# A change to a kernel

A Trainium2 kernel in raw Bass. Each change is traced through the code before it is run; then its result is given, and at the end why.

## The inputs

From the reference program:

~~~python
kernel_name = 'mk_macaron_d1_jaxref_r8_d86179'
_drawn_inputs = setup_inputs
def setup_inputs(seed: int=0):
    np.random.seed(seed)
    _w = jnp.asarray
    def _L0_attn_setup():
        import jax, jax.numpy as jnp
        import numpy as np
        import math
        D_MODEL, D_C, D_R, NH = (128, 128, 32, 16)
        HD = D_MODEL // NH
        B, T = (2, 256)
        def _rope_tables(T, d_R):
            inv_freq = 1.0 / 10000.0 ** (jnp.arange(0, d_R, 2, dtype=jnp.float32) / d_R)
            t = jnp.arange(T, dtype=jnp.float32)
            freqs = jnp.outer(t, inv_freq)
            return (jnp.cos(freqs), jnp.sin(freqs))
        def _rotary_apply(x, cos, sin):
            d = x.shape[-1]
            x1, x2 = (x[..., :d // 2], x[..., d // 2:])
            return jnp.concatenate([x1 * cos - x2 * sin, x2 * cos + x1 * sin], axis=-1)
        key = jax.random.key(seed)
        ks = jax.random.split(key, 8)
        s = lambda fan_in: 1.0 / math.sqrt(fan_in)
        return {'x': jax.random.normal(ks[0], (B, T, D_MODEL), jnp.float32), 'W_kv_down': jax.random.normal(ks[1], (D_MODEL, D_C), jnp.float32) * s(D_MODEL), 'W_k_up': jax.random.normal(ks[2], (D_C, D_MODEL), jnp.float32) * s(D_C), 'W_v_up': jax.random.normal(ks[3], (D_C, D_MODEL), jnp.float32) * s(D_C), 'W_q': jax.random.normal(ks[4], (D_MODEL, D_MODEL), jnp.float32) * s(D_MODEL), 'W_q_rope': jax.random.normal(ks[5], (D_MODEL, D_R), jnp.float32) * s(D_MODEL), 'W_k_rope': jax.random.normal(ks[6], (D_C, D_R), jnp.float32) * s(D_C), 'W_o': jax.random.normal(ks[7], (D_MODEL, D_MODEL), jnp.float32) * s(D_MODEL)}
    _L0_attn_in = _L0_attn_setup()
    def _L0_ffn_setup():
        import jax, jax.numpy as jnp
        import numpy as np
        TOP_K = 8
        NUM_EXPERTS = 32
        CAPACITY = 128
        key = jax.random.key(seed)
        k1, k2, k3, k4 = jax.random.split(key, 4)
        B, S, H, E, F = (2, 128, 128, NUM_EXPERTS, 96)
        return {'hidden_states': jax.random.normal(k1, (B, S, H), dtype=jnp.float32), 'gate_weight': jax.random.normal(k2, (E, H), dtype=jnp.float32) * 0.02, 'gate_up_proj': jax.random.normal(k3, (E, 2 * F, H), dtype=jnp.float32) * 0.02, 'down_proj': jax.random.normal(k4, (E, H, F), dtype=jnp.float32) * 0.02}
    _L0_ffn_in = _L0_ffn_setup()
    _d = {'L0_attn_x': _L0_attn_in['x'], 'L0_attn_W_kv_down': _L0_attn_in['W_kv_down'], 'L0_attn_W_k_up': _L0_attn_in['W_k_up'], 'L0_attn_W_v_up': _L0_attn_in['W_v_up'], 'L0_attn_W_q': _L0_attn_in['W_q'], 'L0_attn_W_q_rope': _L0_attn_in['W_q_rope'], 'L0_attn_W_k_rope': _L0_attn_in['W_k_rope'], 'L0_attn_W_o': _L0_attn_in['W_o'], 'L0_ffn_gate_weight': _L0_ffn_in['gate_weight'], 'L0_ffn_gate_up_proj': _L0_ffn_in['gate_up_proj'], 'L0_ffn_down_proj': _L0_ffn_in['down_proj']}
    _x0 = _d['L0_attn_x']
    _d['L0_attn_x'] = jax.random.normal(jax.random.fold_in(jax.random.key(seed), 1), (2, 1024, 128), dtype=_x0.dtype)
    del _x0
    return _d
def setup_inputs(seed=0):
    import zlib
    import numpy as np
    out = dict(_drawn_inputs(seed))
    spreads = {}
    factors = {'L0_ffn_gate_weight': 8.0, 'L0_ffn_gate_up_proj': 8.0, 'L0_ffn_down_proj': 8.0}
    for name, (base, spread) in spreads.items():
        noise = np.random.default_rng([zlib.crc32(name.encode()), seed]).standard_normal(out[name].shape)
        drawn = base * np.exp(spread * noise) if base else spread * noise
        out[name] = jnp.asarray(drawn.astype(out[name].dtype))
    for name, factor in factors.items():
        out[name] = (out[name] * factor).astype(out[name].dtype)
    return out
~~~

## The kernel

This version passes the check below. Parts that the changes do not touch are left out, as marked.

~~~python
from contextlib import ExitStack
import numpy as np
import concourse.bass as bass
from concourse import mybir
F32 = mybir.dt.float32
F32R = mybir.dt.float32r
BF16 = mybir.dt.bfloat16
ALU = mybir.AluOpType
ACT = mybir.ActivationFunctionType
AX = mybir.AxisListType
P = 128
B, T, D = 2, 1024, 128
N = B * T
NT = N // P
TB = T // P
NH, HD, DR = 16, 8, 32
E, F, TOPK, CAP = 32, 96, 8, 128
CE = 4
NCH = E // CE
BANK = 512
NPAIR = NH // 2
# ... lines 22 to 27 left out
UNROUTED = 4096.0
MASKED = -1e30
LOWEST = -3e38
TAKEN = -1e38
NG = 4
TG = NT // NG
LEAST = CAP * E // TOPK // P + 1
NEAR = (LEAST + 1) * P
RING = 2
# ... lines 37 to 39 left out
STEPS = [(0, 0), (0, 1), (1, 0), (0, 2), (1, 1), (0, 3), (1, 2), (1, 3), (1, 7), (1, 6), (1, 5), (1, 4)]
# ... lines 41 to 43 left out
NS = len(STEPS)
# ... lines 45 to 49 left out
        nq = BANK // w if BANK % w == 0 else 1
        UNITS += [(jt, o, w, q, nq) for q in range(0, 4, nq)]
EARLYU = sum(1 for u in UNITS if u[0] < BANK // P)
NU = len(UNITS)
# ... lines 54 to 59 stand in the diff
    return m if m < TURNED else m + 1
def unit_at(s):
    return s if s < TURNED else s - 1
SHARE = [4, 3, 4, 3, 4, 3, 4, 4, 3, 3, 3, 0]
LASTU = max(n for n in range(NS) if SHARE[n])
LATE = OPENS[1]
TH = BANK // P
# ... lines 67 to 73 stand in the diff
NOPES = [(0, 0), (1, 0), (0, 2), (1, 2), (0, 1), (1, 1), (0, 3), (1, 3)]
ASM = [(side, c, h) for side in range(2) for h in range(2) for c in range(N // BANK)]
ASMBANK = ((2, 3, 4, 5), (0, 6, 7, 2), (3, 4, 5, 1), (0, 6, 7, 2))
NB = 6
# ... lines 78 to 80 left out
def build(nc, x_in, w_kv_down, w_k_up, w_v_up, w_q, w_q_rope, w_k_rope, w_o,
# ... lines 82 to 87 left out
    def flat(a):
        return a.rearrange("p a b -> p (a b)")
# ... lines 90 to 93 left out
    with ctx:
        guT_d = nc.dram_tensor("guT_d", [NCH, P, CE * 2 * F], F32).ap()
        dnT_d = nc.dram_tensor("dnT_d", [NCH, F, CE * D], F32).ap()
        kn_d = nc.dram_tensor("kn_d", [2, NH * HD, N], F32).ap()
        qn_d = nc.dram_tensor("qn_d", [2, NH * HD, N], F32).ap()
        x = sb("x", [P, NT, D])
        xn = sb("xn", [P, NT, D])
        xnT = sb("xnT", [D, N])
        sq = sb("sq", [P, 4, P])
        ident = sq[:, 0, :]
# ... lines 104 to 109 left out
        gate_n = sb("gate_n", [E, D])
        gateT = sb("gateT", [D, E])
# ... lines 112 to 119 left out
        wat = sb("wat", [P, 5, D])
# ... lines 121 to 130 left out
        dns = [sb(f"dns{p}", [F, CE, D]) for p in range(RING)]
# ... lines 132 to 134 left out
        xp = sb("xp", [P, NT, 3, D], BF16, moe)
        rem = [sb(f"rem{g}", [P, TG, D], F32, moe) for g in range(NG)]
        lg = sb("lg", [P, NT, E], F32, moe)
# ... lines 138 to 142 left out
        rep = sb("rep", [P, NT, E], F32, moe)
        maskb = sb("maskb", [P, NT, E], BF16, moe)
# ... lines 145 to 195 left out
        attn = xn
        ps = ctx.enter_context(nc.psum_tensor("ps", [P, 8, BANK], F32))
# ... lines 198 to 205 left out
        stat_done, moments, var_ready, sd_ready, rstd_ready, xn_ready = (
            sem(n) for n in ("stat_done", "moments", "var_ready", "sd_ready", "rstd_ready", "xn_ready"))
        turned, xnT_ready, logits_done = sem("turned"), sem("xnT_ready"), sem("logits_done")
        part0, rem1, part1, split_done = sem("part0"), sem("rem1"), sem("part1"), sem("split_done")
        lg_copied, soft, exp_done, weigh_step, pr_ready, info_step, info_ready, top8, replaced, routed, unrouted = (
            sem(n) for n in ("lg_copied", "soft", "exp_done", "weigh_step", "pr_ready", "info_step", "info_ready", "top8", "replaced",
# ... lines 212 to 220 left out
        placed, combined, y_closed, yT_ready, y_turned, added = (
            sem(n) for n in ("placed", "combined", "y_closed", "yT_ready", "y_turned", "added"))
# ... lines 223 to 238 left out
        scores_done, probs_ready, pv_done, oS_ready, o_turned, oden_ready, attn_ready, wo_done, out_s = (
            sem(n) for n in ("scores_done", "probs_ready", "pv_done", "oS_ready", "o_turned", "oden_ready", "attn_ready",
# ... lines 241 to 247 left out
        def _(e):
# ... lines 249 to 256 left out
            def store_weights(c):
                e.wait_ge(w_copied, 2 * c + 4)
                e.dma_start(guT_d[c], flat3(gus[c][:, :, :, :])).then_inc(w_stored, 16)
                e.dma_start(dnT_d[c], flat(dns[c][:, :, :])).then_inc(w_stored, 16)
# ... lines 261 to 265 left out
            for n, w in enumerate((w_kv_down, w_k_up, w_v_up, w_q, w_o)):
                e.dma_start(wat[:, n, :], w).then_inc(watt_in, 16)
# ... lines 268 to 274 left out
            e.wait_ge(added, NG + RING)
# ... lines 276 to 279 left out
            def store_nope(u):
# ... lines 281 to 284 left out
                for r, src in enumerate(parts):
                    e.dma_start(dst[r, :, piece(c)], raw(src[:, :])).then_inc(nope_stored[u], 16)
# ... lines 287 to 290 left out
            def stage_pair(pair, p, part):
                for h in range(2):
                    rows = bass.ds((pair * 2 + h) * HD, HD)
                    cols = slice(part * B * BANK, (part + 1) * B * BANK)
# ... lines 295 to 299 left out
            def pair_step(pair, p, half):
                stage_shift(pair + 1, 1 - p, 0)
                e.wait_ge(scores_done, pair * 2 * NS + 2 * EARLY + 2)
                stage_pair(pair + RING, p, 0)
                stage_shift(pair + 1, 1 - p, 1)
                e.wait_ge(scores_done, (pair + 1) * 2 * NS)
# ... lines 306 to 314 left out
            ring_loop(e, pair_step, 0, NPAIR - RING - 1)
            for j in range(HALFQ):
                stage_shift(NPAIR - 1, 1, j)
            e.wait_ge(added, 2 * NG + RING)
            for c in range(RING, NCH):
                e.dma_start(flat3(gus[c][:, :, :, :]), guT_d[c]).then_inc(w_back[c - RING], 16)
                e.dma_start(flat(dns[c][:, :, :]), dnT_d[c]).then_inc(w_back[c - RING], 16)
            for i, g in enumerate(YORDER):
                b, r = g * TG // TB, g * TG % TB
                e.wait_ge(added, 2 * NG + i + 1 + RING)
# ... lines 325 to 327 left out
        def _(e):
# ... lines 329 to 335 left out
            e.sem_inc(attn_ready, 2)
# ... lines 337 to 346 left out
            e.wait_ge(consts_in, 32)
            e.tensor_copy(beforeb[:, :], sq[:, 1, :]).then_inc(bf_consts, 1)
            def split(k):
                for q in range(2):
# ... lines 351 to 357 stand in the diff
                    e.tensor_tensor(xp[:, t, 2, :], rem[g][:, :, :], xp[:, t, 1, :], ALU.subtract).then_inc(split_done, 1)
            e.wait_ge(iota_in, 16)
            e.tensor_copy(iotab[:, :], iota_s[:, 0:P]).then_inc(bf_consts, 1)
            split(0)
            e.tensor_copy(identb[:, :], sq[:, 0, :]).then_inc(bf_consts, 1)
            e.tensor_copy(maskQ, sq[:, 3, :]).then_inc(bf_consts, 1)
            e.tensor_scalar(minus[:, :], ident, -1.0, None, ALU.mult).then_inc(table_const, 1)
# ... lines 365 to 375 left out
            e.wait_ge(xn_ready, 2 * NT)
# ... lines 377 to 384 left out
            def stage_values(pair, p):
                e.wait_ge(pv_done, NS * (pair + 1))
                e.tensor_copy(Vst[p][:, :, :, 0:HD], V[:, :, bass.ds(pair * 2, 2), :]).then_inc(vst_ready, 1)
            def causal(pair, p):
                for n in DIAG:
                    j, kt = STEPS[n]
                    lo = kt * P - j * BANK
                    for b in range(B):
                        e.wait_ge(probs_ready, pair * 2 * NS + 2 * n + b + 1 + RING)
                        block = probs[n % RING][:, 2 * b:2 * b + 2, lo:lo + P]
                        e.affine_select(block, block, [[0, 2], [1, P]], ALU.is_ge, zero, base=0, channel_multiplier=-1).then_inc(masked, 1)
                    if n == DIAG[2] and pair + 1 < NPAIR:
                        stage_values(pair + 1, 1 - p)
            for k, (side, c, h) in enumerate(ASM):
                if h == 0:
# ... lines 400 to 405 left out
                    for to in range(2):
                        e.tensor_copy(st[1][to][0:ROPE3, piece(c)], st[0][0][0:ROPE3, piece(c)]).then_inc(rope_copied, 1)
# ... lines 408 to 410 left out
            for pair in range(NPAIR):
                causal(pair, pair % RING)
            e.wait_ge(vst_ready, NPAIR)
            e.wait_ge(wo_done, 1)
            split(1)
        @blk.scalar
        def _(e):
# ... lines 418 to 421 left out
            e.sem_inc(xnT_ready, RING)
# ... lines 423 to 426 left out
            def root(m, i):
                g = ORDER[m][i]
                t = slice(g * TG, (g + 1) * TG)
# ... lines 430 to 438 stand in the diff
                    if after and g >= 1:
# ... lines 440 to 452 stand in the diff
            def info_high(k):
                e.wait_ge(pr_ready, k + 1)
                e.activation(info[:, 2, :, :], pr[:, :, :], ACT.Copy).then_inc(info_step, 1)
            def info_mid(k):
                e.wait_ge(info_step, 3 * k + 2)
                e.activation(info[:, 3, :, :], wr[:, :, :], ACT.Copy).then_inc(info_step, 1)
            def experts(k):
                def gather_out(c, p):
                    e.wait_ge(gathered, k * NCH + c + 1)
                    e.wait_ge(gu_done, k * NCH + c + 1)
                    e.activation(flat(bufT[p][:, :, :]), ps[:, 0, :], ACT.Copy).then_inc(bufT_ready, 1)
                def step(c, p, h=0, first=False, last=False):
                    e.wait_ge(gu_done, k * NCH + c + 1 + RING)
                    e.wait_ge(silu_step, 2 * (k * NCH + c) + 1)
                    e.activation(flat(th[:, :, :]), ps[0:F, 1, :], ACT.Tanh, scale=0.5).then_inc(th_ready, 1)
                    if first and k == 0:
                        copy_weights(6)
                    if not last:
# ... lines 471 to 474 left out
                    for q in range(CE):
                        ins = e.activation(eoh[p][:, q, :], ps[:, 1, q * D:(q + 1) * D], ACT.Copy, scale=wslot[p][:, q:q + 1])
# ... lines 477 to 484 left out
                step(NCH - 1, 1, last=True)
                for i, j in enumerate(YORDER):
# ... lines 487 to 490 left out
                    e.activation(yT[:, j * BANK:(j + 1) * BANK], ps[:, 4 + j, :], ACT.Copy).then_inc(yT_ready, 1)
            def copy_weights(c):
                e.wait_ge(gu_turned, c + 1)
                e.activation(gus[c][:, :, :, :].rearrange("p (g e) s f -> p g (e s f)", g=2), ps[:, 4:6, 0:CE * F], ACT.Copy).then_inc(w_copied, 1)
                e.wait_ge(w_turned, c + 1)
                e.activation(flat(dns[c][:, :, :]), ps[0:F, 6, :], ACT.Copy).then_inc(w_copied, 1)
            root(0, 0)
            e.wait_ge(gate_turned, 1)
            e.activation(gateT[:, :], ps[:, 2, 0:E], ACT.Copy).then_inc(gate_copied, 1)
            root(0, 1)
            turned_out(0, 0)
            root(0, 2)
            first_part(0, 0)
            turned_out(0, 1)
            root(0, 3)
            copy_logits(0, 0)
            table_for(ACT.Exp)
            first_part(0, 1)
            copy_weights(0)
            turned_out(0, 2)
# ... lines 511 to 525 left out
            for c in range(NC):
                rows = slice(c * DR, (c + 1) * DR)
                e.activation(stacked[rows, :], sq[rows, 0, rows], ACT.Copy).then_inc(units_stacked, 1)
            for g in range(NG):
                root(1, g)
            e.wait_ge(w_stored, 32 * (NCH - RING))
            def compressed(i):
                c = YORDER[i]
                e.wait_ge(ckv_done, i + 1)
                e.activation(ckvT[:, c * BANK:(c + 1) * BANK], ps[:, 2 + i % RING, :], ACT.Copy).then_inc(ckvT_ready, 1)
            transposed(1, after=compressed)
            def low_high(side):
                e.wait_ge(low_done, side + 1)
                e.activation(lh[side][:, :], ps[:, side, :], ACT.Copy).then_inc(lowh_ready, 1)
            def rope_high(side):
                e.wait_ge(rsum_ready, side + 1)
                e.activation(rh[side][:, :], ra[side][:, :], ACT.Copy).then_inc(hi_ready, 1)
            def assembled(k):
                side, c, h = ASM[k]
                e.wait_ge(asm_done, k + 1)
                e.activation((Qst, Kst)[side][0][h][0:ROWS, piece(c)], ps[0:ROWS, ASMBANK[k // NC][c], :], ACT.Copy).then_inc(asm_act, 1)
            def nope_high(u):
# ... lines 548 to 550 left out
                e.activation(nh[u % NB][:, :], ps[:, u % NC, :], ACT.Copy).then_inc(nh_ready, 1)
            def nope_low(u):
                e.wait_ge(rest_done, u + 1)
                e.activation(nl[u % NB][:, :], ps[:, u % NC, :], ACT.Copy).then_inc(nl_ready, 1)
# ... lines 555 to 567 left out
            for g in range(NG):
                e.wait_ge(v_done, g + 1)
                e.activation(V[:, TG * g:TG * (g + 1), :, :].rearrange("p a b c -> p (a b c)"), ps[:, g, :], ACT.Copy).then_inc(v_ready, 1)
            def copy_values(pair, j):
                e.wait_ge(pv_done, (pair + 2) * NS + CLOSES[j] + 1)
                e.wait_ge(o_turned, pair * 2 + j + 1)
                e.activation(oS[j][:, :], ps[:, 4 + j, :], ACT.Copy).then_inc(oS_ready, 1)
            def pair_step(pair, p, half, first=False):
                for n, (j, kt) in enumerate(STEPS):
                    lo = max(0, kt * P - j * BANK)
                    for b in range(B):
                        e.wait_ge(scores_done, pair * 2 * NS + 2 * n + b + 1)
                        if b == 0:
                            e.wait_ge(pv_done, (pair + 2) * NS + n + 1 - RING)
                        e.activation(probs[n % RING][:, 2 * b:2 * b + 2, lo:BANK], ps[:, 2 * b:2 * b + 2, lo:BANK],
                                     ACT.Exp, scale=SCALE).then_inc(probs_ready, 1)
                    if n == 0 and not first:
                        copy_values(pair - 1, 1)
                    if n == CLOSES[0] + 2:
                        copy_values(pair, 0)
# ... lines 588 to 608 stand in the diff
            first_part(1, 3)
            copy_logits(1, 3)
            exps(1)
            info_high(1)
# ... lines 613 to 615 left out
        def _(e):
            e.sem_inc(added, RING)
            def tiles(g):
                return range(g * TG, (g + 1) * TG)
            def group(g):
                return slice(g * TG, (g + 1) * TG)
# ... lines 622 to 628 stand in the diff
                e.tensor_tensor(x[:, group(g), :], x[:, group(g), :], ps[:, bank, :].rearrange("p (t d) -> p t d", d=D), ALU.add).then_inc(added, 1)
            def stat(m, i):
                if m == 0:
                    e.wait_ge(x_in_s[i], 16)
                else:
                    e.wait_ge(added, NG * (m - 1) + i + 1 + RING)
                for t in tiles(ORDER[m][i]):
                    e.bn_stats(stats[:, t, :], x[:, t, :]).then_inc(stat_done, 1)
            def moment(m, i):
                e.wait_ge(stat_done, NT * m + TG * (i + 1))
                for t in tiles(ORDER[m][i]):
                    e.bn_aggr(mv[:, t, :], stats[:, t, :]).then_inc(moments, 1)
            def variance(m, i):
                t = group(ORDER[m][i])
                e.wait_ge(moments, NT * m + TG * (i + 1))
                e.tensor_scalar(var[:, t], mv[:, t, 1], EPS, None, ALU.add).then_inc(var_ready, 1)
            def norm(m, i):
                g = ORDER[m][i]
                e.wait_ge(sd_ready, m * NG + i + 1)
                e.reciprocal(rstd[:, group(g)], sd[:, group(g)]).then_inc(rstd_ready, 1)
                e.wait_ge(rstd_ready, m * NG + i + 1)
                if m >= 1:
                    e.wait_ge(split_done, NG)
# ... lines 652 to 677 stand in the diff
            def active(k):
                a0 = 3 * k
                e.tensor_reduce(least[:, TG:NT], pos_of(k, 1, NG)[0:1], AX.X, ALU.min).then_inc(act_step, 1)
                e.wait_ge(act_step, a0 + 1)
                e.tensor_scalar(least[:, TG:NT], least[:, TG:NT], float(CAP), None, ALU.is_lt).then_inc(act_step, 1)
                e.wait_ge(act_step, a0 + 2)
                e.tensor_reduce(nactf[:, :], least[:, TG:NT], AX.X, ALU.add).then_inc(act_step, 1)
                e.wait_ge(act_step, a0 + 3)
                e.tensor_scalar(nact[:, :], nactf[:, :], float(TG), float(LEAST), ALU.add, ALU.max).then_inc(nact_ready, 1)
            def below_best(k):
                e.wait_ge(top8, (k + 1) * NT)
                e.tensor_tensor(ze[:, :, 0:E], lg[:, :, :], t8[:, :, 0:1].broadcast_to([P, NT, E]), ALU.subtract).then_inc(soft, 1)
                e.tensor_tensor(ze[:, :, E:E + TOPK], t8[:, :, :], t8[:, :, 0:1].broadcast_to([P, NT, TOPK]), ALU.subtract).then_inc(soft, 1)
            def weights(k):
                e.wait_ge(exp_done, k + 1)
                e.tensor_reduce(den[:, :], ze[:, :, E:E + TOPK], AX.X, ALU.add).then_inc(weigh_step, 1)
# ... lines 694 to 696 left out
                e.scalar_tensor_tensor(out=pr[:, :, :], in0=ze[:, :, 0:E], scalar=0.25, in1=wide_of(rden[:, :]), op0=ALU.mult, op1=ALU.mult).then_inc(pr_ready, 1)
            def weight_rest(k):
                e.wait_ge(info_step, 3 * k + 1)
                e.tensor_tensor(wr[:, :, :], pr[:, :, :], info[:, 2, :, :], ALU.subtract).then_inc(info_step, 1)
            def weight_last(k):
                e.wait_ge(info_step, 3 * k + 3)
                e.wait_ge(info_const, 2 * (k + 1))
                e.tensor_tensor(info[:, 4, :, :], wr[:, :, :], info[:, 3, :, :], ALU.subtract).then_inc(info_ready, 1)
# ... lines 705 to 710 left out
            def still_hots(c, p, first=0, last=STILL):
                for t in range(first, last):
                    hot(c, p, t).then_inc(still_ready, 1)
            def more_hots(c, p, n):
# ... lines 715 to 733 stand in the diff
                    e.wait_ge(bf_consts, 2)
                masked_positions(k, 0, 1)
                e.wait_ge(posm_ready, 2 * k + 1)
                still_hots(0, 0)
# ... lines 738 to 741 left out
            def experts(k):
                e.wait_ge(nact_ready, k + 1)
                n = e.value_load(nact[0:1, 0:1], min_val=LEAST, max_val=NT)
                def slots(c, p):
# ... lines 746 to 750 left out
                    e.scalar_tensor_tensor(out=tok[p][:, :], in0=idx[:, :, 1], scalar=float(P), in1=idx[:, :, 0],
                                           op0=ALU.mult, op1=ALU.add).then_inc(slot_step, 1)
                    e.tensor_tensor(wtmp[:, :], idx[:, :, 2], idx[:, :, 3], ALU.add).then_inc(slot_step, 1)
                    e.wait_ge(slot_step, 2 * u + 2)
                    e.tensor_tensor(wslot[p][:, :], wtmp[:, :], idx[:, :, 4], ALU.add).then_inc(slots_ready, 1)
# ... lines 756 to 766 left out
                def step(c, p):
                    u = k * NCH + c
                    last = c == NCH - 1
                    if last:
# ... lines 771 to 773 left out
                    e.scalar_tensor_tensor(out=flat(ga[:, :, :]), in0=flat(th[:, :, :]), scalar=1.0, in1=ps[0:F, 1, :],
                                           op0=ALU.add, op1=ALU.mult).then_inc(silu_step, 1)
                    e.wait_ge(silu_step, 2 * u + 2)
                    e.tensor_tensor(flat(hT[:, :, :]), flat(ga[:, :, :]), ps[0:F, 2, :], ALU.mult).then_inc(silu_step, 1)
                    if last:
# ... lines 779 to 784 left out
                    if not last:
                        slots(c + 1, 1 - p)
                    e.wait_ge(eoh_ready, u + 1)
                    for q in range(CE):
                        ins = e.scalar_tensor_tensor(out=eol[p][:, q, :], in0=ps[:, 1, q * D:(q + 1) * D], scalar=wslot[p][:, q:q + 1],
                                                     in1=eoh[p][:, q, :], op0=ALU.mult, op1=ALU.subtract)
# ... lines 791 to 804 left out
            def front(m):
                stat(m, 0)
                stat(m, 1)
                moment(m, 0)
                variance(m, 0)
                stat(m, 2)
                moment(m, 1)
                variance(m, 1)
                norm(m, 0)
                stat(m, 3)
                moment(m, 2)
                variance(m, 2)
                norm(m, 1)
                moment(m, 3)
                variance(m, 3)
                norm(m, 2)
# ... lines 821 to 835 left out
            def rotate(side):
                e.wait_ge(rope_done, side + 1)
                e.tensor_tensor(ra[side][:, :], ps[:, 4 + 2 * side, :], cs[:, 0, :], ALU.mult).then_inc(ra_ready, 1)
                if side:
                    e.wait_ge(rsum_ready, side)
                e.tensor_tensor(rb[:, :], ps[:, 5 + 2 * side, :], cs[:, 1, :], ALU.mult).then_inc(rb_ready, 1)
                e.wait_ge(ra_ready, side + 1)
                e.wait_ge(rb_ready, side + 1)
                e.tensor_tensor(ra[side][:, :], ra[side][:, :], rb[:, :], ALU.add).then_inc(rsum_ready, 1)
            def rope_low(side):
                e.wait_ge(hi_ready, side + 1)
                e.tensor_tensor(rl[side][:, :], ra[side][:, :], rh[side][:, :], ALU.subtract).then_inc(lo_ready, 1)
            def low_rest(side):
                e.wait_ge(lowh_ready, side + 1)
                e.tensor_tensor(ll[side][:, :], ps[:, side, :], lh[side][:, :], ALU.subtract).then_inc(lowl_ready, 1)
# ... lines 851 to 862 left out
            def maxima(pair, first, last, banks=RING):
                for m in range(first, last):
# ... lines 865 to 868 left out
                    to = mxh[0 if jt < TH else 1 + o // BANK][:, q:q + nq, jt % TH]
                    e.wait_ge(mscores_done, pair * NU + m + 1)
                    if nq == 1 and o + w == (jt + 1) * P:
                        if pair * NU + m >= RING:
                            e.wait_ge(mx_ready, pair * NU + m + 1)
                        e.tensor_tensor_reduce(summed[m % RING][:, 0:w], s, maskf[:, BANK - w:BANK], 1.0, LOWEST,
                                               ALU.add, ALU.max, to).then_inc(mx_ready, 1)
                    else:
                        e.tensor_reduce(to, s.rearrange("p (q k) -> p q k", k=w), AX.X, ALU.max).then_inc(mx_ready, 1)
            def shift(pair, j):
# ... lines 879 to 881 left out
                e.tensor_scalar(shf[j][:, :], ps[0:4 * TH, 7 - j, 0:P], -1.0, None, ALU.mult).then_inc(shf_ready, 1)
# ... lines 883 to 885 left out
            def normalise(pair, j):
# ... lines 887 to 889 left out
                e.wait_ge(attn_ready, u + 2)
                e.reciprocal(ord_[:, :, :], o[:, :, :, HD]).then_inc(oden_ready, 1)
                e.wait_ge(oden_ready, u + 1)
                for b in range(B):
                    dst = attn[:, b * TB + 4 * j:b * TB + 4 * j + 4, pair * 2 * HD:(pair + 1) * 2 * HD].rearrange("p t (h c) -> p t h c", h=2)
                    ins = e.tensor_tensor(dst, o[:, :, 2 * b:2 * b + 2, 0:HD],
                                          ord_[:, :, 2 * b:2 * b + 2].unsqueeze(3).broadcast_to([P, 4, 2, HD]), ALU.mult)
                ins.then_inc(attn_ready, 1)
            def attend(pair, first=False, last=False):
                if not last:
                    maxima(pair + 1, 0, BEFORE[1])
                if not first:
# ... lines 902 to 907 stand in the diff
                    normalise(pair, 0)
                    maxima(pair + 1, turned_at, NU)
                    join(pair + 1)
                    shift(pair + 1, 1)
            e.wait_ge(mask_const, 2)
            maxima(0, 0, NU, banks=4)
            join(0)
            shift(0, 1)
# ... lines 916 to 924 stand in the diff
                add(2, g)
        @blk.tensor
        def _(e):
# ... lines 928 to 932 left out
            e.sem_inc(pv_done, 2 * NS)
            e.sem_inc(oS_ready, 2)
            e.sem_inc(o_turned, 2)
            def idle_work(bank, times):
# ... lines 937 to 949 stand in the diff
                    turn(n, g, src)
                    if after and g >= 1:
# ... lines 952 to 964 stand in the diff
                idle_work(4, idle)
                e.wait_ge(nat_in[c % WRING], 32 * (c // WRING + 1))
                for q in range(2 * CE):
                    ins = e.transpose(ps[:, 4 + q // CE, (q % CE) * F:(q % CE + 1) * F], wgn[c % WRING][:, q, :], ident[0:F, 0:F])
                ins.then_inc(gu_turned, 1)
                e.wait_ge(w_copied, 2 * c + 2)
# ... lines 971 to 978 stand in the diff
                    e.matmul(ps[:, own, 0:TG * E], beforeb[:, :], flat(maskb[:, 0:TG, :]), start=True, stop=False, skip_group_check=True)
                    for t in range(TG - 1):
                        ins = e.matmul(ps[:, own, (t + 1) * E:TG * E].rearrange("p (t e) -> p t e", e=E), onesb[:, :],
                                       maskb[:, t:t + 1, :].broadcast_to([P, TG - 1 - t, E]), start=False, stop=t == TG - 2, skip_group_check=True)
                    ins.then_inc(pos_done, 1)
                    e.matmul(ps[:, rest, TG * E:], zerosb[:, 0:P], zerosb[:, TG * E:], start=True, stop=False, skip_group_check=True)
                else:
                    e.matmul(ps[:, rest, g * TG * E:(g + 1) * TG * E], beforeb[:, :], flat(maskb[:, g * TG:(g + 1) * TG, :]), start=False, stop=False, skip_group_check=True)
                for t in range(g * TG, (g + 1) * TG):
                    to = max(t + 1, TG)
                    if to < NT:
                        ins = e.matmul(ps[:, rest, to * E:].rearrange("p (t e) -> p t e", e=E), onesb[:, :],
                                       maskb[:, t:t + 1, :].broadcast_to([P, NT - to, E]), start=False, stop=t == NT - 2, skip_group_check=True)
                if g == NG - 1:
                    ins.then_inc(pos_done, 1)
            def experts(k):
# ... lines 995 to 997 left out
                def index(c, p, t, first=False, last=False):
                    for q in range(CE):
                        ins = e.matmul(ps[:, 3, q * 8:q * 8 + 5], onehot[p][:, bass.ds(t, 1), q, :].rearrange("p o c -> p (o c)"),
                                       info[:, :, bass.ds(t, 1), c * CE + q].rearrange("p w a -> p (w a)"),
                                       start=first and q == 0, stop=last, skip_group_check=True)
                    if last:
                        ins.then_inc(indexed, 1)
                def gather_tile(c, p, t, with_index, first=False, last=False):
                    for part in range(3):
                        ins = e.matmul(ps[:, 0, :], xp[:, bass.ds(t, 1), part, :].rearrange("p o d -> p (o d)"),
                                       onehot[p][:, bass.ds(t, 1), :, :].rearrange("p o e c -> p (o e c)"),
                                       start=first and part == 0, stop=last and part == 2, skip_group_check=True)
                    if last:
                        ins.then_inc(gathered, 1)
                    if with_index:
                        index(c, p, t, first, last)
# ... lines 1014 to 1021 left out
                def gather_more(c, p, with_index=True):
# ... lines 1023 to 1026 left out
                    gather_tile(c, p, n - 1, with_index, last=True)
                def find(c, p):
# ... lines 1029 to 1034 left out
                    index(c, p, n - 1, last=True)
                def turn_sums(i):
                    e.wait_ge(yT_ready, k * NC + i + 1)
                    e.wait_ge(added, 2 * k * NG + i + 1)
# ... lines 1039 to 1128 left out
            e.transpose(ps[:, 2, 0:E], gate_n[:, :], ident[0:E, 0:E]).then_inc(gate_turned, 1)
# ... lines 1130 to 1152 left out
            def compress(i):
                c = YORDER[i]
                e.wait_ge(xnT_ready, NG + i + 1 + RING)
                if i >= RING:
                    e.wait_ge(ckvT_ready, i - 1)
                e.matmul(ps[:, 2 + i % RING, :], wat[:, 0, :], xnT[:, c * BANK:(c + 1) * BANK], start=True, stop=True).then_inc(ckv_done, 1)
            transposes(1, xn, compress)
            def rope(side):
                src = (xnT, ckvT)[side]
# ... lines 1162 to 1166 left out
            def low(side):
                src = (xnT, ckvT)[side]
# ... lines 1169 to 1197 left out
            def nope(u):
                side, c = NOPES[u]
                src, w = ((xnT, 3), (ckvT, 1))[side]
                if u >= NC:
                    e.wait_ge(nl_ready, u - NC + 1)
                e.matmul(ps[:, u % NC, :], wat[:, w, :], src[:, c * BANK:(c + 1) * BANK], start=True, stop=True, skip_group_check=True).then_inc(nope_done, 1)
# ... lines 1204 to 1219 left out
            e.wait_ge(xnT_ready, 2 * NG + RING)
# ... lines 1221 to 1225 left out
            for r in range(len(ASM) // NC):
                if r == 1:
                    idle_work(0, 5)
                assemble(r)
            def maxima(pair, p, half, first, last, banks=RING):
                for m in range(first, last):
# ... lines 1232 to 1240 left out
                    bank = 7 - place_of(m) % banks
# ... lines 1242 to 1250 left out
                    if covered:
                        e.matmul(ps[:, bank, :].rearrange("p (q k) -> p q k", k=w), identb[:, :],
                                 maskQw[:, 2 * P - w:2 * P].unsqueeze(1).broadcast_to([P, nq, w]), start=True, stop=False, skip_group_check=True)
                    for i in range(nq):
                        h, b = (q0 + i) // B, (q0 + i) % B
                        ins = e.matmul(ps[:, bank, i * w:(i + 1) * w], Qst[p][h][0:ROWS, column(b, jt * P):column(b, jt * P) + P],
# ... lines 1257 to 1261 left out
            def turn_maxima(pair, j):
# ... lines 1263 to 1266 left out
                e.transpose(ps[0:4 * TH, 7 - j, 0:P], (mxh[0], mx)[j][:, :, :].rearrange("p q t -> p (q t)"), ident).then_inc(mx_turned, 1)
# ... lines 1268 to 1272 left out
            e.wait_ge(ones_in, 16 * 2 * RING)
            def turn_out(pair, j):
                u = pair * 2 + j
                e.wait_ge(oS_ready, u + 1 + 2)
# ... lines 1277 to 1282 stand in the diff
                for b in range(B):
                    e.wait_ge(probs_ready, pair * 2 * NS + 2 * n + b + 1)
                    for h in range(2):
                        ins = e.matmul(ps[:, 2 * b + h, lo:BANK], Kst[p][h][0:ROWS + 1, column(b, kt * P):column(b, kt * P) + P],
# ... lines 1287 to 1292 left out
            def pair_step(pair, p, half, first=False, last=False):
                e.wait_ge(vst_ready, pair + 1)
                def unit(n, k, of):
                    if not last:
                        maxima(pair + 1, 1 - p, half + p, BEFORE[n] + SHARE[n] * k // of, BEFORE[n] + SHARE[n] * (k + 1) // of)
                def weighted(n):
                    j, kt = STEPS[n]
                    lo = max(0, kt * P - j * BANK)
                    e.wait_ge(probs_ready, pair * 2 * NS + 2 * n + 2 + RING)
                    if n in DIAG:
                        e.wait_ge(masked, pair * B * len(DIAG) + B * (DIAG.index(n) + 1))
                    if n == OPENS[j]:
                        e.wait_ge(attn_ready, pair * 2 + j + 1)
# ... lines 1306 to 1313 left out
                for n in range(NS):
                    if n == 1 and not first:
                        turn_out(pair - 1, 1)
                    if n == 0 and not last:
# ... lines 1318 to 1324 left out
                    if n + 1 < NS:
                        scores(pair, p, n + 1, unit)
                    elif not last:
                        e.wait_ge(shift_in[0][1 - p], 32 * (half + p + 1))
# ... lines 1329 to 1334 stand in the diff
            for pair in range(NPAIR):
# ... lines 1336 to 1351 stand in the diff
            turn(3, 3, xn, 4)
            logits(1, 2, 2)
            logits(1, 3, 2)
            idle_work(0, 2)
            positions(1, 0)
            idle_work(0, 2)
            positions(1, 1)
            idle_work(0, 2)
            positions(1, 2)
            idle_work(0, 2)
            positions(1, 3)
# ... lines 1363 to 1367 left out
    before = (a[:, None] < a[None, :]).astype(np.float32)
# ... lines 1369 to 1380 left out
def kernel(**inputs):
# ... lines 1382 to 1389 left out
    args.append(nc.dram_tensor("out_0", (B, T, D), F32, kind="ExternalOutput").ap())
# ... lines 1391 to 1393 left out
~~~

## The check

Each version is built for the chip and then run in the instruction-level simulator with its race detector on. The run must end, and the outputs must be finite and agree with the reference within bounds. A version can fail by a data race, a semaphore race, a deadlock, NaN or inf, wrong values, a read of memory that it has not written, or a refusal by the build. The simulator fills memory that was never written with NaN and refuses most reads of bytes that still belong to an earlier tile.

## Change 1, to the kernel above

~~~diff
--- before.py
+++ after.py
@@ -54,6 +54,8 @@
 TURNED = EARLYU + 1
 def column(b, t):
     return (t // BANK * B + b) * BANK + t % BANK
+def turn_bank(n, i):
+    return WBANK[i] if n == 2 and i < RING else i % RING
 def piece(c):
     return slice(column(c // HALFQ, c % HALFQ * BANK), column(c // HALFQ, c % HALFQ * BANK) + BANK)
 def place_of(m):
@@ -67,7 +69,10 @@
 BEFORE = [sum(SHARE[:n]) for n in range(NS + 1)]
 NC = N // BANK
 YORDER = (2, 3, 1, 0)
-ORDER = ((0, 1, 2, 3), YORDER, (0, 1, 2, 3))
+HORDER = (0, 2, 1, 3)
+ORDER = ((0, 1, 2, 3), YORDER, HORDER)
+TORDER = ((0, 1, 2, 3), YORDER, HORDER, HORDER)
+WBANK = (6, 7, 2, 3)
 LBANK = ((2, 7), (6, 7))
 PBANK = ((2, 3), (6, 5))
 VALUES = [4 * NC + 2 + 4 * g for g in range(NG)]
@@ -351,7 +356,8 @@
                     e.tensor_copy(info[:, q, :, :], tokinfo_s[:, :, q:q + 1].broadcast_to([P, NT, E])).then_inc(info_const, 1)
                 for g in range(NG):
                     u = k * NG + g
-                    t = slice(g * TG, (g + 1) * TG)
+                    to = ORDER[2 * k][g]
+                    t = slice(to * TG, (to + 1) * TG)
                     e.wait_ge(rem1, u + 1)
                     e.tensor_copy(xp[:, t, 1, :], rem[g][:, :, :]).then_inc(part1, 1)
                     e.wait_ge(part1, u + 1)
@@ -430,9 +436,9 @@
                 e.wait_ge(var_ready, m * NG + i + 1)
                 e.activation(sd[:, t], var[:, t], ACT.Sqrt).then_inc(sd_ready, 1)
             def turned_out(n, i):
-                g = YORDER[i] if n == 1 else i
+                g = TORDER[n][i]
                 e.wait_ge(turned, n * NG + i + 1)
-                e.activation(xnT[:, g * BANK:(g + 1) * BANK], ps[:, i % RING, :], ACT.Copy).then_inc(xnT_ready, 1)
+                e.activation(xnT[:, g * BANK:(g + 1) * BANK], ps[:, turn_bank(n, i), :], ACT.Copy).then_inc(xnT_ready, 1)
             def transposed(n, after=None):
                 for g in range(NG):
                     turned_out(n, g)
@@ -440,13 +446,15 @@
                         after(g - 1)
                 if after:
                     after(NG - 1)
-            def first_part(k, g):
+            def first_part(k, i):
+                g = ORDER[2 * k][i]
                 t = slice(g * TG, (g + 1) * TG)
-                e.wait_ge(xn_ready, 2 * k * NT + (g + 1) * TG)
+                e.wait_ge(xn_ready, 2 * k * NT + (i + 1) * TG)
                 e.activation(xp[:, t, 0, :], xn[:, t, :], ACT.Copy).then_inc(part0, 1)
-            def copy_logits(k, g):
-                e.wait_ge(logits_done, k * NG + g + 1)
-                e.activation(flat(lg[:, g * TG:(g + 1) * TG, :]), ps[:, LBANK[k][g % RING], g * TG * E:(g + 1) * TG * E], ACT.Copy).then_inc(lg_copied, 1)
+            def copy_logits(k, i):
+                g = ORDER[2 * k][i]
+                e.wait_ge(logits_done, k * NG + i + 1)
+                e.activation(flat(lg[:, g * TG:(g + 1) * TG, :]), ps[:, LBANK[k][i % RING], g * TG * E:(g + 1) * TG * E], ACT.Copy).then_inc(lg_copied, 1)
             def exps(k):
                 e.wait_ge(soft, 2 * (k + 1))
                 e.activation(ze[:, :, :], ze[:, :, :], ACT.Exp).then_inc(exp_done, 1)
@@ -588,21 +596,22 @@
             pair_step(0, 0, 0, first=True)
             ring_loop(e, pair_step, 1, NPAIR - 2)
             pair_step(NPAIR - 1, 1, 0)
-            copy_values(NPAIR - 1, 1)
             table_for(ACT.Sqrt)
-            transposed(2)
             root(2, 0)
             root(2, 1)
+            copy_values(NPAIR - 1, 1)
+            turned_out(2, 2)
+            turned_out(2, 3)
             turned_out(3, 0)
-            root(2, 2)
             first_part(1, 0)
-            root(2, 3)
             turned_out(3, 1)
             copy_logits(1, 0)
+            first_part(1, 1)
+            root(2, 2)
+            copy_logits(1, 1)
+            root(2, 3)
             table_for(ACT.Exp)
-            first_part(1, 1)
             turned_out(3, 2)
-            copy_logits(1, 1)
             first_part(1, 2)
             turned_out(3, 3)
             copy_logits(1, 2)
@@ -622,7 +631,7 @@
             def add(n, i):
                 if n == 1:
                     e.wait_ge(wo_done, i + 1)
-                    g, bank = i, 2 + i % RING
+                    g, bank = HORDER[i], WBANK[i]
                 else:
                     e.wait_ge(y_turned, (n // 2) * NG + i + 1)
                     g, bank = YORDER[i], i % RING
@@ -652,26 +661,29 @@
                 for t in tiles(g):
                     e.tensor_scalar(xn[:, t, :], x[:, t, :], mv[:, t, 0:1], rstd[:, t:t + 1],
                                     ALU.subtract, ALU.mult).then_inc(xn_ready, 1)
-            def rest_of(k, g):
-                e.wait_ge(part0, k * NG + g + 1)
-                e.tensor_tensor(rem[g][:, :, :], xn[:, group(g), :], xp[:, group(g), 0, :], ALU.subtract).then_inc(rem1, 1)
+            def rest_of(k, i):
+                g = group(ORDER[2 * k][i])
+                e.wait_ge(part0, k * NG + i + 1)
+                e.tensor_tensor(rem[i][:, :, :], xn[:, g, :], xp[:, g, 0, :], ALU.subtract).then_inc(rem1, 1)
             def wide_of(a, n=E):
                 return a.unsqueeze(2).broadcast_to([P, NT, n])
-            def best(k, g):
-                e.wait_ge(lg_copied, k * NG + g + 1)
+            def best(k, i):
+                g = ORDER[2 * k][i]
+                e.wait_ge(lg_copied, k * NG + i + 1)
                 for t in tiles(g):
                     e.max(t8[:, t, :], lg[:, t, :]).then_inc(top8, 1)
-                e.wait_ge(top8, k * NT + (g + 1) * TG)
+                e.wait_ge(top8, k * NT + (i + 1) * TG)
                 for t in tiles(g):
                     e.match_replace(rep[:, t, :], t8[:, t, :], lg[:, t, :], LOWEST).then_inc(replaced, 1)
-            def choice(k, g):
-                e.wait_ge(replaced, k * NT + (g + 1) * TG)
-                e.tensor_scalar(maskb[:, group(g), :], rep[:, group(g), :], TAKEN, None, ALU.is_lt).then_inc(routed, 1)
-                e.tensor_scalar(rep[:, group(g), :], rep[:, group(g), :], TAKEN, UNROUTED, ALU.is_ge, ALU.mult).then_inc(unrouted, 1)
+            def choice(k, i):
+                g = group(ORDER[2 * k][i])
+                e.wait_ge(replaced, k * NT + (i + 1) * TG)
+                e.tensor_scalar(maskb[:, g, :], rep[:, g, :], TAKEN, None, ALU.is_lt).then_inc(routed, 1)
+                e.tensor_scalar(rep[:, g, :], rep[:, g, :], TAKEN, UNROUTED, ALU.is_ge, ALU.mult).then_inc(unrouted, 1)
             def pos_of(k, first, last):
                 return ps[:, PBANK[k][first > 0], first * TG * E:last * TG * E].rearrange("p (t e) -> p t e", e=E)
             def masked_positions(k, first, last):
-                e.wait_ge(unrouted, k * NG + last)
+                e.wait_ge(unrouted, k * NG + (1 if last == 1 else NG))
                 e.wait_ge(pos_done, 2 * k + 1 + (first > 0))
                 t = slice(first * TG, last * TG)
                 e.tensor_tensor(posm[:, t, :], pos_of(k, first, last), rep[:, t, :], ALU.add).then_inc(posm_ready, 1)
@@ -715,19 +727,59 @@
                 with e.Fori(STILL, n - 1) as t:
                     hot(c, p, t)
                 hot(c, p, n - 1).then_inc(hot_ready, 1)
+            def choose_first():
+                rest_of(0, 0)
+                best(0, 0)
+                norm(0, 3)
+                choice(0, 0)
+                best(0, 1)
+                rest_of(0, 1)
+                choice(0, 1)
+                best(0, 2)
+                rest_of(0, 2)
+                choice(0, 2)
+                best(0, 3)
+                choice(0, 3)
+            def half_early():
+                for i in range(RING):
+                    e.wait_ge(turned, 2 * NG + i + 1)
+                    e.tensor_copy(xnT[:, HORDER[i] * BANK:(HORDER[i] + 1) * BANK], ps[:, turn_bank(2, i), :]).then_inc(xnT_ready, 1)
+                for i in range(RING):
+                    add(1, i)
+                for i in range(RING):
+                    stat(2, i)
+                for i in range(RING):
+                    moment(2, i)
+                    variance(2, i)
+                norm(2, 0)
+            def choose_second():
+                norm(2, 1)
+                rest_of(1, 0)
+                add(1, 2)
+                add(1, 3)
+                stat(2, 2)
+                best(1, 0)
+                choice(1, 0)
+                moment(2, 2)
+                variance(2, 2)
+                stat(2, 3)
+                best(1, 1)
+                choice(1, 1)
+                moment(2, 3)
+                variance(2, 3)
+                norm(2, 2)
+                rest_of(1, 1)
+                norm(2, 3)
+                best(1, 2)
+                rest_of(1, 2)
+                choice(1, 2)
+                best(1, 3)
+                choice(1, 3)
             def route(k):
-                rest_of(k, 0)
-                best(k, 0)
-                norm(2 * k, 3)
-                choice(k, 0)
-                best(k, 1)
-                rest_of(k, 1)
-                choice(k, 1)
-                best(k, 2)
-                rest_of(k, 2)
-                choice(k, 2)
-                best(k, 3)
-                choice(k, 3)
+                if k == 0:
+                    choose_first()
+                else:
+                    choose_second()
                 below_best(k)
                 rest_of(k, 3)
                 if k == 0:
@@ -902,6 +954,7 @@
                     normalise(pair - 1, 1)
                 if last:
                     normalise(pair, 0)
+                    half_early()
                 else:
                     turned_at = BEFORE[CLOSES[0] + 3]
                     maxima(pair + 1, BEFORE[1], turned_at)
@@ -916,9 +969,6 @@
             for pair in range(NPAIR):
                 attend(pair, first=pair == 0, last=pair == NPAIR - 1)
             normalise(NPAIR - 1, 1)
-            for g in range(NG):
-                add(1, g)
-            front(2)
             route(1)
             experts(1)
             for g in range(NG):
@@ -937,13 +987,13 @@
                 for _ in range(times):
                     e.matmul(ps[:, bank, :], zerosb[:, 0:P], zerosb[:, :], start=True, stop=True, skip_group_check=True)
             def turn(n, i, src, idle=0):
-                g = YORDER[i] if n == 1 else i
+                g = TORDER[n][i]
                 e.wait_ge(xnT_ready, n * NG + i + 1)
-                idle_work(i % RING, idle)
+                idle_work(turn_bank(n, i), idle)
                 if n != 2:
                     e.wait_ge(xn_ready, (n - n // 3) * NT + (i + 1) * TG)
                 for q in range(TG):
-                    ins = e.transpose(ps[:, i % RING, q * P:(q + 1) * P], src[:, g * TG + q, :], ident)
+                    ins = e.transpose(ps[:, turn_bank(n, i), q * P:(q + 1) * P], src[:, g * TG + q, :], ident)
                 ins.then_inc(turned, 1)
             def transposes(n, src, after=None):
                 for g in range(NG):
@@ -952,13 +1002,14 @@
                         after(g - 1)
                 if after:
                     after(NG - 1)
-            def logits(k, g, idle=1):
-                if g >= RING:
-                    e.wait_ge(lg_copied, k * NG + g - RING + 1)
-                idle_work(LBANK[k][g % RING], idle)
-                e.wait_ge(xnT_ready, 3 * k * NG + g + 1 + RING)
+            def logits(k, i, idle=1):
+                g = ORDER[2 * k][i]
+                if i >= RING:
+                    e.wait_ge(lg_copied, k * NG + i - RING + 1)
+                idle_work(LBANK[k][i % RING], idle)
+                e.wait_ge(xnT_ready, 3 * k * NG + i + 1 + RING)
                 for t in range(g * TG, (g + 1) * TG):
-                    ins = e.matmul(ps[:, LBANK[k][g % RING], t * E:(t + 1) * E], xnT[:, t * P:(t + 1) * P], gateT[:, :], start=True, stop=True)
+                    ins = e.matmul(ps[:, LBANK[k][i % RING], t * E:(t + 1) * E], xnT[:, t * P:(t + 1) * P], gateT[:, :], start=True, stop=True)
                 ins.then_inc(logits_done, 1)
             def turn_weights(c, idle=1):
                 e.wait_ge(w_copied, 2 * c + 1)
@@ -971,8 +1022,9 @@
                 for q in range(CE):
                     ins = e.transpose(ps[0:F, 6, q * D:(q + 1) * D], wdn[c % WRING][:, q, :], ident)
                 ins.then_inc(w_turned, 1)
-            def positions(k, g):
-                e.wait_ge(routed, k * NG + g + 1)
+            def positions(k, i):
+                g = ORDER[2 * k][i]
+                e.wait_ge(routed, k * NG + i + 1)
                 own, rest = PBANK[k]
                 if g == 0:
                     e.wait_ge(lg_copied, k * NG + 3)
@@ -1277,6 +1329,12 @@
                 for q in range(4):
                     ins = e.transpose(ps[:, 4 + j, q * P:(q + 1) * P], oS[j][:, q * P:(q + 1) * P], ident)
                 ins.then_inc(o_turned, 1)
+            def project_out(i):
+                g = HORDER[i]
+                e.wait_ge(xnT_ready, 2 * NG + i + 1 + RING)
+                for t in range(g * TG, (g + 1) * TG):
+                    ins = e.matmul(ps[:, WBANK[i], (t - g * TG) * D:(t - g * TG + 1) * D], xnT[:, t * P:(t + 1) * P], wat[:, 4, :], start=True, stop=True)
+                ins.then_inc(wo_done, 1)
             def scores(pair, p, n, unit=None):
                 j, kt = STEPS[n]
                 lo = max(0, kt * P - j * BANK)
@@ -1329,6 +1387,13 @@
                         scores(pair + 1, 1 - p, 0)
                     if n == LASTU + 1 and not last:
                         turn_maxima(pair + 1, 1)
+                    if last and n == NS - 3:
+                        e.wait_ge(attn_ready, 2 * NPAIR + 1)
+                        for i in range(RING):
+                            turn(2, i, attn)
+                    if last and n == NS - 2:
+                        for i in range(RING):
+                            project_out(i)
                     weighted(n)
             e.wait_ge(shift_in[0][0], 32)
             scores(0, 0, 0)
@@ -1336,16 +1401,12 @@
                 pair_step(pair, pair % RING, pair // RING, first=pair == 0, last=pair == NPAIR - 1)
             turn_out(NPAIR - 1, 1)
             e.wait_ge(attn_ready, 2 * NPAIR + 2)
-            transposes(2, attn)
-            for g in range(NG):
-                e.wait_ge(xnT_ready, 2 * NG + g + 1 + RING)
-                e.wait_ge(added, NG + g + 1)
-                for q in range(TG):
-                    t = g * TG + q
-                    ins = e.matmul(ps[:, 2 + g % RING, q * D:(q + 1) * D], xnT[:, t * P:(t + 1) * P], wat[:, 4, :], start=True, stop=True)
-                ins.then_inc(wo_done, 1)
-            turn(3, 0, xn, 20)
-            turn(3, 1, xn, 4)
+            for i in range(RING, NG):
+                turn(2, i, attn)
+            for i in range(RING, NG):
+                project_out(i)
+            turn(3, 0, xn, 2)
+            turn(3, 1, xn, 2)
             logits(1, 0, 2)
             turn(3, 2, xn, 4)
             logits(1, 1, 2)
~~~

### Trace

1. Hunks in diff order.
 - `turn_bank(n, i)`: a PSUM bank for each transpose, 6 and 7 for n=2, i<2, else `i % 2`.
 - `HORDER=(0,2,1,3)`, `ORDER[2]`, `TORDER`, `WBANK=(6,7,2,3)`.
 - gpsimd `split`: the `xp` slice follows `ORDER[2*k]`.
 - scalar `turned_out`, `first_part`, `copy_logits`: group from the order, counts from `i`.
 - scalar tail: `root(2,0)`, `root(2,1)` move ahead of `copy_values(7,1)`; `transposed(2)` is replaced by two `turned_out`; the second half is reordered.
 - vector `add`: `HORDER`, `WBANK`.
 - vector `rest_of`, `best`, `choice`, `masked_positions`: same reindexing.
 - vector `choose_first`, `half_early`, `choose_second`; `half_early` joins the last `attend`; `add(1,·)` and `front(2)` leave the tail.
 - tensor `turn`, `logits`, `positions`: reindexed.
 - tensor `project_out`; early turns at n=NS-3, early projections at n=NS-2; new tail.

2. Does the early transpose read finished attention rows? `normalise(pair, j)` writes tiles `b*TB+4*j` to `+4`, with TB=8. For j=0 these are tiles 0-3 and 8-11, groups 0 and 2, which are `HORDER[0]` and `HORDER[1]`. `attn_ready` starts at 2, and each normalise waits for u+2 and adds one. After u=14 it is 17, which equals `2 * NPAIR + 1`. That gate is exact; the tail wait of 18 covers u=15.

3. Are banks 6 and 7 free at n=9 of pair 7? They held maxima for the next pair, and `unit` issues none when `last`. The reads by `shift(7, ·)` sit in `attend(6)`, earlier on the vector queue than the normalise that raises `attn_ready` to 17, and pair 7's scores depended on those shifts. The banks are free.

4. `xnT_ready` now has two incrementing engines. It starts at 2 and reaches 10 after n=0 and n=1. `turn(2,0)` waits for 9 and `turn(2,1)` for 10, so both pass. The vector copies take it to 11 and 12. `project_out(0)` waits for 11, `project_out(1)` for 12, and both precede `turn(2,2)` on the tensor queue. The scalar's `turned_out(2,2)` waits for `turned` 11, so it cannot overtake the vector's second increment. Each count has one meaning, and `project_out(0)` overwrites bank 6 only after the copy out of bank 6.

5. `half_early` against the scalar queue. `add(1,0)` takes `added` from 6 to 7, and `stat(2,0)` waits for `NG*(2-1)+0+1+2` = 7. `variance(2,0)` releases `root(2,0)`, which the scalar reaches after its last exponential. `norm(2,0)` waits for that `sd_ready`. Then the vector reaches `normalise(7,1)`, fed by `copy_values(7,1)` and `turn_out(7,1)`. The chain moves. `norm(2,0)` overwrites group 0 of `xn`, alias `attn`, after `turned` 9 was seen.

6. gpsimd's `e.wait_ge(wo_done, 1)` before `split(1)` can now be met during step n=10, before `weighted(10)` and `weighted(11)`. `split` writes `info` at once, while its `xp` part still waits on `rem1`. Neighbouring MoE tensors are allocated through `moe`. Whether `info` shares bytes with `probs` or the staged values is in left-out allocation lines. `scores(11)` is already issued ahead on the tensor queue, so its operands are safe; the rest stays open, a possible overlap.

7. The n=3 transposes. `turn(3,0)` waits for `xnT_ready` 13 and `xn_ready` (3-1)*16+4 = 36, which `norm(2,0)` gives. `turn(3,1)` waits for 14 and 40, which `norm(2,1)`, first in `choose_second`, gives. `logits(1,0)` uses `LBANK[1][0]` = 6, read earlier by `add(1,0)`; `xn_ready` 40 comes from a vector instruction after that read. `logits(1,0)` waits for `xnT_ready` 15, given by `turned_out(3,0)`. This far all queues advance.

8. Next on the tensor queue come `turn(3, 2, xn, 4)` and then `logits(1, 1, 2)`, unchanged context lines. `turn(3,2)` waits for `xn_ready` 32 + 3*4 = 44. With 16 increments for m=0, 16 for m=1 and 4 for each group of m=2, the value after `norm(2,1)` is 40. The value 44 needs `norm(2,2)`. Where is `norm(2, 2)` on the vector queue?

9. `choose_second` in order: `norm(2,1)`, `rest_of(1,0)`, `add(1,2)`, `add(1,3)`, `stat(2,2)`, `best(1,0)`, `choice(1,0)`, `moment(2,2)`, `variance(2,2)`, `stat(2,3)`, `best(1,1)`, `choice(1,1)`, `moment(2,3)`, `variance(2,3)`, then `norm(2,2)`. `best(1,1)` begins with `e.wait_ge(lg_copied, k * NG + i + 1)`, a wait for 6. Could an offset make 6 come early? For k=0 the same line waits for 1 to 4 against four copies, and `logits` reuses a bank on `k * NG + i - RING + 1`, so the counts carry no offset. `copy_logits(1,0)` gives 5; 6 is `copy_logits(1,1)`.

10. `copy_logits(1,1)` on the scalar waits for `logits_done` 6, from `logits(1,1)` on the tensor queue. That stands behind `turn(3,2)`. The cycle: `turn(3,2)` waits for `norm(2,2)`; `norm(2,2)` stands behind `best(1,1)`; `best(1,1)` waits for `copy_logits(1,1)`; that waits for `logits(1,1)`; and that stands behind `turn(3,2)`.

11. Can reordering break it? The Trainium skill's TensorE page says only LDWEIGHTS is pulled ahead while matmuls stay in program order, and its PSUM page calls the vector queue strict FIFO. The semaphore waits are explicit, so no queue can pass its head. The scalar order agrees with logits coming first: `copy_logits(1, 1)` stands before `turned_out(3, 2)`. The old `route` placed `norm(2 * k, 3)` after `best(k, 0)` only, with norms 0 to 2 in `front(2)`, so the old tensor order was satisfied.

12. Remaining places. `positions(1, ·)` in order 0, 2, 1, 3 opens the `rest` bank at g=0 and closes it at g=3; additions commute, so the order is harmless. `masked_positions` waits for 1 or NG unrouted counts, which covers the new order.

13. Ranking. The three-engine cycle of steps 8 to 10 holds on every schedule and is reached at the start of the second FFN. The early `info` write of step 6 would come earlier but is only possible. The forecast is a hang, tensor at `xn_ready` 44, vector at `lg_copied` 6, scalar at `logits_done` 6.

Verdict before the run: it deadlocks (chance of passing: 3 in 100).

### Result

The version deadlocked.

~~~text
DeadlockException: Deadlock detected!
simulate(): machine quiescent with 70 timeline(s) still parked — deadlock:
  core 0 I-1502: parked on SemWait { wait: SyncWait { sync_type: semaphore, id: 137, ant_name: Some("logits_done"), wait_mode: sem_ge_imm, wait_value: Some(6), wait_reg: None }, receive_overhead_ns: 8 }
  core 0 I-364: parked on SemWait { wait: SyncWait { sync_type: semaphore, id: 181, ant_name: Some("added"), wait_mode: sem_ge_imm, wait_value: Some(11), wait_reg: None }, receive_overhead_ns: 0 }
[cut]
~~~

## Trying a fix

Step 10 found it: parked `logits_done` 6 is `copy_logits(1, 1)`; `added` 11 is only downstream, and the rest is cut. `logits(1, 1, 2)` must precede `turn(3, 2, xn, 4)`. Step 6's likely early `info` write needs `wo_done` 3, restoring the old order.

~~~diff
--- before.py
+++ after.py
@@ -418,5 +418,5 @@
                 causal(pair, pair % RING)
             e.wait_ge(vst_ready, NPAIR)
-            e.wait_ge(wo_done, 1)
+            e.wait_ge(wo_done, RING + 1)
             split(1)
         @blk.scalar
@@ -1409,6 +1409,6 @@
             turn(3, 1, xn, 2)
             logits(1, 0, 2)
+            logits(1, 1, 2)
             turn(3, 2, xn, 4)
-            logits(1, 1, 2)
             turn(3, 3, xn, 4)
             logits(1, 2, 2)
~~~

`logits(1, 1)` needs `xnT_ready` 16 from `turned_out(3, 1)`, so `lg_copied` 6 now precedes `norm(2, 2)` and `xn_ready` 44. Bank 7 is free, since `norm(2, 1)` follows `add(1, 1)`. The third projection follows `attn_ready` 18 and the last `weighted`, so `info` is written after attention. Left-out allocations of `stats`, `mv` and `rstd`, written by `half_early`, could still hide an overlap. Chance of passing: 83 in 100.

The patched version passed the check.

The run confirms that `logits(1, 1, 2)` ahead of `turn(3, 2, xn, 4)` cures the cycle; the patched version was not run on a chip. The `RING + 1` wait adds more order than the deadlock needed and gives up the early constant writes to `info`. A later wait on gpsimd releases nothing earlier, so it is the move that breaks the cycle. "needs `wo_done` 3" is too strong: the overlap was guessed from left-out allocations, as was the forecast's doubt about `stats`.

## Why change 1 failed

The rule is the code's explicit waits together with in-order queues: a wait cannot be met by an instruction that can run only after work queued behind that wait, whether its inputs or its place in its own queue make it so. The Trainium skill's PSUM and TensorE pages state the queue order. Before the change, `front(2)` ran norms 0 to 2 before `route(1)`, so the old tensor order was satisfied. A chip would hang too (not run).

The trace in hindsight. The forecast of a hang was right, and the printed message shows the scalar's wait; the forecast waits of the tensor and vector engines are not in the printed part. Step 10 decided it, joining the count of step 8 to the queue order of step 9. Step 6 rested on left-out allocation lines, and the patched version delays that `info` write, so its pass does not test the early one. The lines behind steps 3, 4 and 12 stand unchanged in the patched version, which met no race in its simulator run.

To carry over. When instructions are reordered across several in-order engine queues, follow each wait's producer back through its own queue, and on through the queues that feed the work ahead of it there, and check that none of the work it depends on stands behind the waiting instruction. Here, moving `norm(2, 2)` behind `best(1, 1)` required moving `logits(1, 1)` ahead of `turn(3, 2)`.
